# A change to a kernel

A Trainium2 kernel in Tile for eight cores. Each change is traced through the code before it is run; then its result is given, and at the end why.

## The reference

~~~python
import numpy as np
import jax
import jax.numpy as jnp
def _softmax(x, axis=-1):
    return jax.nn.softmax(x, axis=axis)
def _gelu(x):
    return jax.nn.gelu(x, approximate=True)
def _silu(x):
    return jax.nn.silu(x)
def _sigmoid(x):
    return jax.nn.sigmoid(x)
def _layernorm(x, axis=-1, eps=1e-5):
    m = jnp.mean(x, axis=axis, keepdims=True)
    v = jnp.var(x, axis=axis, keepdims=True)
    return (x - m) / jnp.sqrt(v + eps)
def _scatter_add(tgt, idx, src, axis=0):
    return tgt.at[idx].add(src)
def _segment_sum(src, seg, n):
    return jax.ops.segment_sum(src, seg, n)
kernel_name = 'mk_conv_seq_d2_conv_nchw64_9b43a4'
def setup_float32(seed: int = 0):
    np.random.seed(seed)
    _w = jnp.asarray
    def _rec_inputs():
        import jax
        import jax.numpy as jnp
        _gk = jax.random.key(0)
        x = -0.0005207 + 1.001 * jax.random.normal(jax.random.fold_in(_gk, 1), (8, 64, 64, 64), jnp.float32)
        return x
    x = _rec_inputs()
    def _L0_conv_setup():
        import jax, jax.numpy as jnp
        import numpy as np
        INTER = 32
        def conv1x1(x, w, b):
            return jnp.einsum('bchw,oc->bohw', x, w) + b[None, :, None, None]
        key = jax.random.key(0)
        ks = jax.random.split(key, 12)
        B, C, H, W = (8, 64, 64, 64)
        inter = INTER
        s_in = 1.0 / np.sqrt(C)
        s_int = 1.0 / np.sqrt(inter)
        return {'x': jax.random.normal(ks[0], (B, C, H, W), jnp.float32), 'g_w': jax.random.normal(ks[1], (inter, C), jnp.float32) * s_in, 'g_b': jax.random.normal(ks[2], (inter,), jnp.float32) * s_in, 'theta_w': jax.random.normal(ks[3], (inter, C), jnp.float32) * s_in, 'theta_b': jax.random.normal(ks[4], (inter,), jnp.float32) * s_in, 'phi_w': jax.random.normal(ks[5], (inter, C), jnp.float32) * s_in, 'phi_b': jax.random.normal(ks[6], (inter,), jnp.float32) * s_in, 'W_w': jax.random.normal(ks[7], (C, inter), jnp.float32) * s_int, 'W_b': jax.random.normal(ks[8], (C,), jnp.float32) * s_int, 'Wz1_w': jax.random.normal(ks[9], (C, inter), jnp.float32) * s_int, 'Wz1_b': jax.random.normal(ks[10], (C,), jnp.float32) * s_int, 'mb': jax.random.normal(ks[11], (inter, 256), jnp.float32)}
    _L0_conv_all = _L0_conv_setup()
    _L0_conv_in = {k: v for k, v in _L0_conv_all.items() if k in ('g_w', 'g_b', 'theta_w', 'theta_b', 'phi_w', 'phi_b', 'W_w', 'W_b', 'Wz1_w', 'Wz1_b', 'mb', )}
    del _L0_conv_all
    def _L1_conv_setup():
        import jax, jax.numpy as jnp
        import numpy as np
        key = jax.random.key(0)
        k1, k2 = jax.random.split(key)
        B, C, H, W = (8, 64, 64, 64)
        x = jax.random.normal(k1, (B, C, H, W), dtype=jnp.float32)
        stdv = 1.0 / np.sqrt(C)
        weight = jax.random.uniform(k2, (C, C), dtype=jnp.float32, minval=-stdv, maxval=stdv)
        return {'x': x, 'weight': weight}
    _L1_conv_all = _L1_conv_setup()
    _L1_conv_in = {k: v for k, v in _L1_conv_all.items() if k in ('weight', )}
    del _L1_conv_all
    return {
        "x": x,
        "L0_conv_g_w": _L0_conv_in["g_w"],
        "L0_conv_g_b": _L0_conv_in["g_b"],
        "L0_conv_theta_w": _L0_conv_in["theta_w"],
        "L0_conv_theta_b": _L0_conv_in["theta_b"],
        "L0_conv_phi_w": _L0_conv_in["phi_w"],
        "L0_conv_phi_b": _L0_conv_in["phi_b"],
        "L0_conv_W_w": _L0_conv_in["W_w"],
        "L0_conv_W_b": _L0_conv_in["W_b"],
        "L0_conv_Wz1_w": _L0_conv_in["Wz1_w"],
        "L0_conv_Wz1_b": _L0_conv_in["Wz1_b"],
        "L0_conv_mb": _L0_conv_in["mb"],
        "L1_conv_weight": _L1_conv_in["weight"],
    }
def reference_float32(x, L0_conv_g_w, L0_conv_g_b, L0_conv_theta_w, L0_conv_theta_b, L0_conv_phi_w, L0_conv_phi_b, L0_conv_W_w, L0_conv_W_b, L0_conv_Wz1_w, L0_conv_Wz1_b, L0_conv_mb, L1_conv_weight):
    import jax
    import jax.numpy as jnp
    def _L0_conv_ref(x, g_w, g_b, theta_w, theta_b, phi_w, phi_b, W_w, W_b, Wz1_w, Wz1_b, mb):
        import jax, jax.numpy as jnp
        import numpy as np
        INTER = 32
        def conv1x1(x, w, b):
            return jnp.einsum('bchw,oc->bohw', x, w) + b[None, :, None, None]
        b, c, h, w = x.shape
        inter = g_w.shape[0]
        g_x = conv1x1(x, g_w, g_b).reshape(b, inter, -1)
        theta_x = conv1x1(x, theta_w, theta_b).reshape(b, inter, -1)
        phi_x = conv1x1(x, phi_w, phi_b).reshape(b, inter, -1)
        f = jnp.einsum('bcn,bcm->bnm', theta_x, phi_x)
        f_div_C = jax.nn.softmax(f, axis=-1)
        y = jnp.einsum('bnm,bcm->bcn', f_div_C, g_x)
        y = y.reshape(b, inter, h, w)
        W_y = conv1x1(y, W_w, W_b)
        f1 = jnp.einsum('bcn,ck->bnk', phi_x, mb)
        scale = jnp.float32(int(inter) ** (-0.5))
        f_div_C1 = jax.nn.softmax(f1 * scale, axis=-1)
        y1 = jnp.einsum('bnk,ck->bcn', f_div_C1, mb)
        y1 = y1.reshape(b, inter, h, w)
        W_y1 = conv1x1(y1, Wz1_w, Wz1_b)
        return W_y + x + W_y1
    def _L1_conv_ref(x, weight):
        import jax, jax.numpy as jnp
        import numpy as np
        B, C, H, W = x.shape
        N = H * W
        xf = x.reshape(B, C, N)
        g_x = jnp.transpose(xf, (0, 2, 1))
        f = jnp.einsum('bic,bcj->bij', g_x, xf)
        adj = jax.nn.softmax(f, axis=-1)
        support = jnp.einsum('bnc,cd->bnd', g_x, weight)
        y = jnp.einsum('bij,bjc->bic', adj, support)
        y = jnp.transpose(y, (0, 2, 1)).reshape(B, C, H, W)
        return y + x
    def _gn(v, G=32, eps=1e-5):
        B_, C_, H_, W_ = v.shape
        g = v.reshape(B_, G, C_ // G, H_, W_)
        m = jnp.mean(g, axis=(2, 3, 4), keepdims=True)
        s = jnp.var(g, axis=(2, 3, 4), keepdims=True)
        return ((g - m) / jnp.sqrt(s + eps)).reshape(v.shape)
    def _ln_c(v, eps=1e-6):
        m = jnp.mean(v, axis=1, keepdims=True)
        s = jnp.var(v, axis=1, keepdims=True)
        return (v - m) / jnp.sqrt(s + eps)
    def _ln_t(v, eps=1e-5):
        m = jnp.mean(v, axis=-1, keepdims=True)
        s = jnp.var(v, axis=-1, keepdims=True)
        return (v - m) / jnp.sqrt(s + eps)
    def _to_tokens(v):
        B_, C_, H_, W_ = v.shape
        return v.reshape(B_, C_, H_ * W_).transpose(0, 2, 1)
    def _from_tokens(t, like):
        B_, C_, H_, W_ = like.shape
        return t.transpose(0, 2, 1).reshape(B_, C_, H_, W_)
    x = _L0_conv_ref(x, L0_conv_g_w, L0_conv_g_b, L0_conv_theta_w, L0_conv_theta_b, L0_conv_phi_w, L0_conv_phi_b, L0_conv_W_w, L0_conv_W_b, L0_conv_Wz1_w, L0_conv_Wz1_b, L0_conv_mb)
    x = _L1_conv_ref(x, L1_conv_weight)
    return x
_drawn_inputs = setup_float32
def setup_float32(seed=0):
    import zlib
    import numpy as np
    out = dict(_drawn_inputs(seed))
    spreads = {}
    factors = {'L0_conv_phi_b': 2.844}
    for name, (base, spread) in spreads.items():
        noise = np.random.default_rng([zlib.crc32(name.encode()), seed]).standard_normal(out[name].shape)
        drawn = base * np.exp(spread * noise) if base else spread * noise
        out[name] = jnp.asarray(drawn.astype(out[name].dtype))
    for name, factor in factors.items():
        out[name] = (out[name] * factor).astype(out[name].dtype)
    return out
def setup_inputs():
    return {k: jnp.asarray(v).astype(jnp.bfloat16) for k, v in setup_float32(0).items()}
def reference(**inputs):
    out = reference_float32(**{k: v.astype(jnp.float32) for k, v in inputs.items()})
    return jax.tree.map(lambda v: v.astype(jnp.bfloat16), out)
~~~

## The kernel

This version passes the check below.

~~~python
from contextlib import ExitStack
import concourse.bass as bass
import concourse.tile as tile
from concourse import mybir
from concourse.masks import make_identity
BF = mybir.dt.bfloat16
F32 = mybir.dt.float32
AF = mybir.ActivationFunctionType
OP = mybir.AluOpType
AX = mybir.AxisListType
C = 64
N = 4096
CI = 32
NT = 8
NJ = 32
K2 = 85.0
DL = -92.0
LO, HI = 1e-20, 1e25
BLO, BHI = 15.0, 175.0
FORCE = 0
def input_shard_spec():
    return {"x": (("core_a", "core_b", "hbm"), None, None, None)}
def kernel(tc, ins, outs):
    nc = tc.nc
    out = outs[0]
    groups = [list(range(8))]
    scale = float(CI) ** -0.5
    bufs = {"e3": 6, "e2": 14, "es": 10, "et": 2}
    with (
        tc.sbuf_pool(name="const", bufs=1) as cp,
        tc.sbuf_pool(name="work", bufs=2) as wp,
        tc.sbuf_pool(name="epool", bufs=2) as ep,
        tc.psum_pool(name="ps3", bufs=1) as ps3,
        tc.psum_pool(name="ps2", bufs=1) as ps2,
        tc.psum_pool(name="pacc", bufs=1) as pacc,
        tc.psum_pool(name="pm", bufs=2) as pm,
    ):
        ET = mybir.EngineType
        setup = ExitStack()
        setup.enter_context(tc.manual_schedule(engines={ET.PE, ET.Activation, ET.DVE, ET.Pool}))
        xin = ins["x"].rearrange("b c h w -> (b c) (h w)")
        col = lambda n: ins[n].rearrange("(c o) -> c o", o=1)
        tw = cp.tile([32, 65], BF, name="tw")
        pw = cp.tile([32, 65], BF, name="pw")
        YX = cp.tile([128, N], BF, name="YX")
        mbs = cp.tile([128, 256], BF, name="mbs")
        mbc = cp.tile([32, 256], BF, name="mbc")
        wg = cp.tile([32, 64], BF, name="wg")
        w2 = cp.tile([128, 64], BF, name="w2")
        wwst = cp.tile([64, 64], BF, name="wwst")
        bst = cp.tile([128, 4], BF, name="bst")
        ident = cp.tile([128, 128], BF, name="ident")
        onecol = cp.tile([128, 1], BF, name="onecol")
        warm = cp.tile([128, 1], F32, name="warm")
        make_identity(nc, ident[:])
        def loadx(a, b):
            nc.sync.dma_start(out=YX[:, a:b],
                              in_=xin[:, a:b].rearrange("(r p) f -> r p f", r=1).to_broadcast([2, 64, b - a]))
        nc.sync.dma_start(out=tw[:, 0:64], in_=ins["L0_conv_theta_w"][:, :])
        nc.sync.dma_start(out=pw[:, 0:64], in_=ins["L0_conv_phi_w"][:, :])
        loadx(0, 512)
        nc.sync.dma_start(out=tw[:, 64:65], in_=col("L0_conv_theta_b"))
        nc.sync.dma_start(out=pw[:, 64:65], in_=col("L0_conv_phi_b"))
        loadx(512, 1536)
        nc.sync.dma_start(out=wg[:], in_=ins["L0_conv_g_w"][:, :])
        loadx(1536, 2560)
        loadx(2560, N)
        nc.sync.dma_start(out=mbs[96:128, :], in_=ins["L0_conv_mb"][:, :])
        nc.sync.dma_start(out=mbc[:], in_=ins["L0_conv_mb"][:, :])
        junk = cp.tile([128, 512], BF, name="junk")
        nc.vector.memset(junk[:], 0.0)
        nc.vector.memset(warm[:], 0.0)
        nc.scalar.activation(warm[:], warm[:], AF.Exp)
        def heat(k):
            st = ps3.tile([128, 1536], F32, name="st3", tag="s3")
            for _ in range(k):
                nc.tensor.matmul(st[:, 0:512], junk[:, 0:128], junk[:], start=True, stop=True)
        heat(4)
        vg = cp.tile([128, NJ, 33], BF, name="vg")
        vmb = cp.tile([128, 2, 33], BF, name="vmb")
        nc.sync.dma_start(out=wwst[:, 0:32], in_=ins["L0_conv_W_w"][:, :])
        nc.sync.dma_start(out=wwst[:, 32:64], in_=ins["L0_conv_Wz1_w"][:, :])
        for r in range(2):
            pr = slice(r * 64, (r + 1) * 64)
            nc.sync.dma_start(out=w2[pr, :], in_=ins["L1_conv_weight"][:, :])
            nc.sync.dma_start(out=bst[pr, 0:1], in_=col("L0_conv_W_b"))
            nc.sync.dma_start(out=bst[pr, 1:2], in_=col("L0_conv_Wz1_b"))
        nc.sync.dma_start(out=bst[0:32, 2:3], in_=col("L0_conv_g_b"))
        def bank(dt=F32, name="pmt2"):
            return pm.tile([128, 512 if dt == F32 else 1024], dt, name=name, tag="pm")
        TH = cp.tile([128, N], BF, name="TH")
        PH = cp.tile([128, N], BF, name="PH")
        lt = cp.tile([128, 128], BF, name="lt")
        lp = cp.tile([128, 128], BF, name="lp")
        pbias = cp.tile([128, 2], F32, name="pbias")
        nc.vector.memset(pbias[:, 1:2], 0.0)
        eye4 = ident[0:32, 0:32].rearrange("p (r c) -> p r c", r=1).to_broadcast([32, 4, 32])
        e4 = cp.tile([32, 4, 32], BF, name="e4")
        nc.vector.tensor_copy(e4[:], eye4)
        p = bank()
        for r in range(2):
            nc.tensor.matmul(p[r * 64:(r + 1) * 64, 0:128].rearrange("p (r c) -> p r c", r=4), tw[:, 0:64], eye4, start=True, stop=True)
        heat(1)
        nc.vector.tensor_scalar(lt[:], p[:, 0:128], 0.5, None, OP.mult)
        p = bank()
        for r in range(2):
            nc.tensor.matmul(p[r * 64:(r + 1) * 64, 0:128].rearrange("p (r c) -> p r c", r=4), pw[:, 0:64], eye4, start=True, stop=True)
        heat(1)
        nc.vector.tensor_scalar(lp[:], p[:, 0:128], 0.5, None, OP.mult)
        p = bank()
        nc.tensor.matmul(p[:, 0:1], e4[:].rearrange("p r c -> p (r c)"), tw[:, 64:65], start=True, stop=True)
        nc.tensor.matmul(p[:, 1:2], e4[:].rearrange("p r c -> p (r c)"), pw[:, 64:65], start=True, stop=True)
        nc.vector.tensor_copy(pbias[:, 0:1], p[:, 0:1])
        nc.vector.tensor_copy(pbias[96:128, 1:2], p[96:128, 1:2])
        def proj(dst, w, t, eng):
            sl = slice(t * 512, (t + 1) * 512)
            bias = pbias[:, 0:1] if dst is TH else pbias[:, 1:2]
            p = bank()
            nc.tensor.matmul(p[:], w[:], YX[:, sl], start=True, stop=True)
            if eng == "s":
                nc.scalar.activation(dst[:, sl], p[:], AF.Identity, bias=bias)
            else:
                nc.vector.tensor_scalar(dst[:, sl], p[:], bias, None, OP.add)
        gw = cp.tile([128, 32], BF, name="gw")
        def values(t):
            p = bank()
            for j in range(4):
                jj = t * 4 + j
                nc.tensor.matmul(p[:, j * 32:(j + 1) * 32], YX[:, jj * 128:(jj + 1) * 128], gw[:], start=True, stop=True)
            nc.vector.tensor_copy(vg[:, t * 4:(t + 1) * 4, 0:32], p[:, 0:128].rearrange("p (j c) -> p j c", c=32))
        proj(TH, lt, 0, "s")
        proj(PH, lp, 0, "v")
        heat(1)
        wz = cp.tile([128, 128], BF, name="wz")
        bf = cp.tile([128, 4], F32, name="bf")
        zbias = bf[:, 1:2]
        nc.gpsimd.memset(vg[:, :, 32:33], 1.0)
        nc.gpsimd.memset(vmb[:, :, 32:33], 1.0)
        nc.gpsimd.memset(onecol[:], 1.0)
        def setup_g():
            p = bank()
            for r in range(2):
                nc.tensor.matmul(p[r * 64:(r + 1) * 64, 0:32], wg[:], ident[0:32, 0:32], start=True, stop=True)
            nc.vector.tensor_scalar(gw[:], p[:, 0:32], 0.5, None, OP.mult)
        def setup_m():
            p = bank(BF, "pmt")
            nc.tensor.transpose(p[:, 0:32], mbc[:, 0:128], ident[0:32, 0:32])
            nc.tensor.transpose(p[:, 32:64], mbc[:, 128:256], ident[0:32, 0:32])
            nc.tensor.transpose(p[0:64, 64:128], wwst[:], ident[0:64, 0:64])
            nc.vector.tensor_scalar(mbs[96:128, :], mbs[96:128, :], scale, None, OP.mult)
            nc.vector.tensor_copy(vmb[:, :, 0:32], p[:, 0:64].rearrange("p (k c) -> p k c", c=32))
            for h in range(2):
                nc.vector.tensor_copy(wz[0:64, h * 64:(h + 1) * 64], p[0:64, 64:128])
        def setup_b():
            p = bank()
            nc.tensor.matmul(p[:, 0:1], wz[0:32, :], bst[0:32, 2:3], start=True, stop=True)
            nc.vector.tensor_add(bf[:, 0:1], bst[:, 0:1], bst[:, 1:2])
            nc.vector.tensor_add(bf[:, 1:2], bf[:, 0:1], p[:, 0:1])
        for h in range(2):
            nc.gpsimd.tensor_copy(wz[64:128, h * 64:(h + 1) * 64], ident[64:128, 64:128])
        neg = cp.tile([128, 128], BF, name="neg")
        nc.gpsimd.memset(neg[:], -1.0 / 128)
        zd = cp.tile([128, N], BF, name="zd")
        zk = cp.tile([128, N], BF, name="zk")
        zq = cp.tile([128, N], BF, name="zq")
        sel = cp.tile([128, 1], BF, name="sel")
        nc.gpsimd.memset(sel[:], 0.0)
        nc.gpsimd.memset(sel[64:96, :], 1.0)
        half = cp.tile([128, 64], BF, name="half")
        nc.gpsimd.tensor_scalar(half[:], w2[:], 0.5, None, OP.mult)
        wcol = cp.tile([128, NJ], F32, name="wcol")
        cacc = cp.tile([128, NT, 260], F32, name="cacc")
        vc = cp.tile([128, NJ, 65], BF, name="vc")
        nc.gpsimd.memset(vc[:, :, 64:65], 1.0)
        every = cp.tile([128, NT, 8, 260], BF, name="every")
        mine = cp.tile([128, NT, 260], BF, name="mine")
        wbias = cp.tile([128, 1], F32, name="wbias")
        nc.gpsimd.memset(wbias[:], 0.5 * (DL - K2))
        lab = cp.tile([128, NT, 8], F32, name="lab")
        ok4 = cp.tile([128, 4], F32, name="ok4")
        nc.gpsimd.memset(ok4[:], 1.0)
        ball = cp.tile([128, NT, 4], F32, name="ball")
        okf = cp.tile([128, 4], F32, name="okf")
        nc.gpsimd.memset(zk[64:96, :], 1.0)
        nc.gpsimd.memset(zq[96:128, :], 1.0)
        cur = [0]
        live = {k: 0 for k in bufs}
        citems = []
        chains = []
        mustrun = {}
        class Buf:
            def __init__(self, tag, shape, refs):
                while live[tag] >= bufs[tag]:
                    assert citems or mustrun, tag
                    if citems:
                        citems.pop(0)[2]()
                    else:
                        k = min(mustrun)
                        for _, f in mustrun.pop(k):
                            f()
                live[tag] += 1
                self.tag, self.refs = tag, refs
                self.t = ep.tile(shape, BF, name=tag, tag=tag, bufs=bufs[tag])
            def done(self, k=1):
                self.refs -= k
                if self.refs == 0:
                    live[self.tag] -= 1
        def score_tile(width):
            if width == 3:
                return ps3.tile([128, 1536], F32, name="st3", tag="s3")
            return ps2.tile([128, 1024], F32, name="st2", tag="s2")
        acc_of = {}
        def emit_A(n, tiles, width):
            e = Buf("e%d" % width, [128, width * 512], len(tiles))
            st = score_tile(width)
            tall = width == 2 and max(j for _, j in tiles) < NJ
            for b, (t, j) in enumerate(tiles):
                o = st[:, b * 512:(b + 1) * 512]
                qs = slice(t * 512, (t + 1) * 512)
                if j >= NJ:
                    nc.tensor.matmul(o, mbs[96:128, (j - NJ) * 128:(j - NJ + 1) * 128], PH[96:128, qs], start=True, stop=True,
                                     tile_position=(96, 0))
                elif tall:
                    nc.tensor.matmul(o, PH[0:96, j * 128:(j + 1) * 128], TH[0:96, qs], start=True, stop=True)
                else:
                    r = slice(b * 32, b * 32 + 32)
                    nc.tensor.matmul(o, PH[r, j * 128:(j + 1) * 128], TH[r, qs], start=True, stop=True, tile_position=(b * 32, 0))
            w = len(tiles) * 512
            nc.scalar.activation(e.t[:, 0:w], st[:, 0:w], AF.Exp, scale=1.0 / 3 if tall else 1.0)
            def run(start=0):
                for b, (t, j) in list(enumerate(tiles))[start:]:
                    first = t not in acc_of
                    if first and t > 0 and cur[0] == n + LAG:
                        mustrun.setdefault(n + LAG + 1, []).insert(0, (30, lambda: run(b)))
                        return
                    if first:
                        acc_of[t] = pacc.tile([128, 512], F32, name="acc", tag="acc")
                    for it in range(4):
                        off = it * 66 + (33 if j >= NJ else 0)
                        nc.tensor.matmul(acc_of[t][:, off:off + 33], e.t[:, b * 512 + it * 128: b * 512 + (it + 1) * 128],
                                         vmb[:, j - NJ, :] if j >= NJ else vg[:, j, :],
                                         start=first, stop=j == NJ + 1, skip_group_check=True)
                        first = False
                    e.done()
                    if j == NJ + 1:
                        f = epiA(t)
                        f[0]()
                        chains.append([cur[0] + 2, [(264, f[1], 2), (300, f[2], 2), (300, f[3], 2), (250, f[4], 1), (0, f[5], 1)]])
            mustrun.setdefault(n + LAG, []).append((30 + 85 * len(tiles), run))
            return 560 if tall else 400
        def epiA(t):
            av = acc_of[t][:, 0:264].rearrange("p (i k c) -> p (i k) c", i=4, c=33)
            yy = wp.tile([128, 4, 64], BF, name="yy")
            zsq = wp.tile([128, 512], BF, name="zsq")
            qs = slice(t * 512, (t + 1) * 512)
            def s0():
                rl = wp.tile([128, 8, 1], F32, name="rl")
                nc.vector.tensor_copy(lab[:, t, :], av[:, :, 32])
                nc.vector.reciprocal(rl[:], av[:, :, 32:33])
                nc.vector.tensor_tensor(yy[:].rearrange("p i (k c) -> p (i k) c", c=32), av[:, :, 0:32],
                                        rl[:].to_broadcast([128, 8, 32]), OP.mult)
            def s1():
                p = bank(BF, "pmt")
                for it in range(4):
                    nc.tensor.transpose(p[0:64, it * 128:(it + 1) * 128], yy[:, it, :], ident[:])
                nc.vector.tensor_copy(YX[0:64, qs], p[0:64, 0:512])
            def s2():
                p = bank()
                nc.tensor.matmul(p[:], wz[:], YX[:, qs], start=True, stop=True)
                nc.vector.tensor_scalar(zd[:, qs], p[:], zbias, None, OP.add)
                nc.gpsimd.tensor_copy(zk[0:64, qs], zd[0:64, qs])
                nc.gpsimd.tensor_copy(zq[0:64, qs], zd[0:64, qs])
                nc.vector.tensor_mul(zsq[:], zd[:, qs], zd[:, qs])
            def s3():
                p = bank()
                nc.tensor.matmul(p[:], neg[:], zsq[:], start=True, stop=True)
                nc.vector.tensor_copy(zq[64:96, qs], p[64:96, :])
                nc.vector.tensor_copy(zk[96:128, qs], p[96:128, :])
            def s4():
                p = bank()
                for it in range(4):
                    j = t * 4 + it
                    nc.tensor.matmul(p[:, it * 64:(it + 1) * 64], zd[:, j * 128:(j + 1) * 128], half[:], start=True, stop=True)
                    nc.tensor.matmul(p[:, 256 + it:257 + it], zq[:, j * 128:(j + 1) * 128], sel[:], start=True, stop=True)
                nc.vector.tensor_copy(vc[:, t * 4:(t + 1) * 4, 0:64], p[:, 0:256].rearrange("p (j c) -> p j c", c=64))
                nc.vector.tensor_copy(ball[:, t, :], p[:, 256:260])
            def s5():
                nc.scalar.activation(wcol[:, t * 4:(t + 1) * 4], ball[:, t, :], AF.Exp, bias=wbias[:], scale=-0.5)
                new_units(t)
                done_z[0] += 1
            return [s0, s1, s2, s3, s4, s5]
        done_z = [0]
        cqueue = []
        got = {t: 0 for t in range(NT)}
        pend = []
        class Unit:
            def __init__(self, t, u, sym):
                self.t, self.u, self.sym = t, u, sym
                self.e = [None] * 4
                self.d = [None] * 4
        def new_units(t):
            if t < NT - 1:
                us = [Unit(t, t, False)]
                for u in range(t):
                    us += [Unit(t, u, True)] if t < NT - 2 or u < 2 else [Unit(t, u, False), Unit(u, t, False)]
            else:
                rest, seq = list(cqueue), []
                fill = [Unit(t, u, False) for u in range(t + 1)]
                cqueue.clear()
                for u in range(t):
                    mine_u = [q for q in rest if u in (q[1].t, q[1].u)]
                    rest = [q for q in rest if u not in (q[1].t, q[1].u)]
                    seq += mine_u
                    if len(mine_u) < 4 and u > 0:
                        seq += [[cur[0] + 2, fill[0], k] for k in range(4)]
                        fill = fill[1:]
                    seq += [[cur[0] + 2, Unit(u, t, False), 0]]
                    seq += [[cur[0] + 2, seq[-1][1], k] for k in range(1, 4)]
                seq += [[cur[0] + 2, v, k] for v in fill for k in range(4)]
                cqueue.extend(seq)
                return
            for v in us:
                for k in range(4):
                    cqueue.append([cur[0] + 2, v, k])
        def emit_C(n, tiles, width):
            sym = tiles[0][0].sym
            kk = 128 if sym else 96
            e = Buf("e%d" % width, [128, width * 512], sum(5 if sym else 1 for _ in tiles))
            st = score_tile(width)
            for b, (v, k) in enumerate(tiles):
                j = v.u * 4 + k
                nc.tensor.matmul(st[:, b * 512:(b + 1) * 512], zk[0:kk, j * 128:(j + 1) * 128],
                                 zq[0:kk, v.t * 512:(v.t + 1) * 512], start=True, stop=True)
            w = len(tiles) * 512
            nc.scalar.activation(e.t[:, 0:w], st[:, 0:w], AF.Exp, bias=K2 if sym else DL)
            ready = []
            for b, (v, k) in enumerate(tiles):
                v.e[k] = (e, b)
                if not sym:
                    v.d[k] = (e, b)
                if k == 3:
                    ready.append(v)
            def scale_e():
                for b, (v, k) in enumerate(tiles):
                    if v.d[k] is None:
                        d = Buf("es", [128, 512], 1)
                        w = wcol[:, v.u * 4 + k:v.u * 4 + k + 1]
                        if v.d[k] is None:
                            (nc.gpsimd if k % 2 else nc.vector).tensor_scalar(d.t[:], e.t[:, b * 512:(b + 1) * 512], w, w, OP.mult, OP.mult)
                            v.d[k] = (d, 0)
                            e.done()
            if sym:
                for v, k in tiles:
                    v.fix = getattr(v, "fix", []) + [scale_e]
                mustrun.setdefault(n + LAG, []).append((0, scale_e))
            for v in ready:
                items(v, n + LAG)
            return 263 * len(tiles) + 30
        def add(t, p):
            got[t] += 1
            if got[t] == 1:
                nc.vector.tensor_copy(cacc[:, t, :], p[:, 0:260])
            elif got[t] < NT:
                nc.vector.tensor_tensor(cacc[:, t, :], p[:, 0:260], cacc[:, t, :], OP.add)
            else:
                f = epiC(t, p)
                f[0]()
                chains.append([cur[0] + 2, [(140, f[1], 1), (0, f[2], 1)]])
        def items(v, ready):
            tmp = {}
            def direct(h):
                if h == 0:
                    if v.sym:
                        for f in v.fix:
                            f()
                    tmp["d"] = bank()
                p = tmp["d"]
                for k in (2 * h, 2 * h + 1):
                    d, b = v.d[k]
                    for it in range(4):
                        nc.tensor.matmul(p[:, it * 65:(it + 1) * 65], d.t[:, b * 512 + it * 128: b * 512 + (it + 1) * 128],
                                         vc[:, v.u * 4 + k, :], start=k == 0 and it == 0, stop=k == 3, skip_group_check=True)
                    d.done()
                if h == 1:
                    add(v.t, p)
            def trans(it):
                if it == 0:
                    tmp["et"] = Buf("et", [128, 4, 512], 1)
                if it % 2 == 0:
                    tmp["p"] = bank(BF, "pmt")
                o = tmp["p"][:, (it % 2) * 512:(it % 2) * 512 + 512]
                for k in range(4):
                    e, b = v.e[k]
                    nc.tensor.transpose(o[:, k * 128:(k + 1) * 128], e.t[:, b * 512 + it * 128: b * 512 + (it + 1) * 128], ident[:])
                    e.done()
                if it % 2 == 1:
                    for i in (it - 1, it):
                        w = wcol[:, v.t * 4 + i: v.t * 4 + i + 1]
                        nc.vector.tensor_scalar(tmp["et"].t[:, i, :], tmp["p"][:, (i % 2) * 512:(i % 2) * 512 + 512], w, w,
                                                OP.mult, OP.mult)
            def mirrored(h):
                if h == 0:
                    tmp["m"] = bank()
                p = tmp["m"]
                for it in (2 * h, 2 * h + 1):
                    for k in range(4):
                        nc.tensor.matmul(p[:, k * 65:(k + 1) * 65], tmp["et"].t[:, it, k * 128:(k + 1) * 128],
                                         vc[:, v.t * 4 + it, :], start=it == 0 and k == 0, stop=it == 3, skip_group_check=True)
                if h == 1:
                    tmp["et"].done()
                    add(v.u, p)
            def put(f, *hs):
                for h in hs:
                    citems.append([ready, 270, lambda h=h: f(h)])
            if v.sym:
                put(trans, 0, 1)
                if pend:
                    put(pend.pop(), 0, 1)
                put(trans, 2, 3)
                put(direct, 0, 1)
                pend.append(mirrored)
            else:
                put(direct, 0, 1)
                if pend:
                    put(pend.pop(), 0, 1)
        def send(cc, t, n):
            recv = cc.sems[t]
            inc = cc.remote_dma_broadcast_einops(every[:, t, :, 0:n], mine[:, t, 0:n], remote_sem=recv, repeat="R p f -> S p R f")
            cc.wait_inc(recv, inc, acquire=[every[:, t]])
            ov = out.rearrange("r c h w -> c r (h w)")
            for a in range(2):
                nc.sync.dma_start(out=ov[:, :, t * 512 + a * 256: t * 512 + (a + 1) * 256],
                                  in_=every[a * 64:(a + 1) * 64, t, :, 0:256])
        def in_range(dst, src, n, lo, hi):
            ok = wp.tile([128, 64], F32, name="ok")
            nc.vector.tensor_scalar(ok[:, 0:n], src, lo, None, OP.is_ge)
            nc.vector.scalar_tensor_tensor(ok[:, 0:n], src, hi, ok[:, 0:n], OP.is_le, OP.mult)
            nc.vector.tensor_reduce(dst, ok[:, 0:n], AX.X, OP.min)
        sent = [0]
        def epiC(t, acc):
            yo = wp.tile([128, 2, 2, 64], BF, name="yo")
            def s0():
                sm = wp.tile([128, 260], F32, name="csum")
                nc.vector.tensor_tensor(sm[:], acc[:, 0:260], cacc[:, t, :], OP.add)
                av = sm[:].rearrange("p (i c) -> p i c", c=65)
                rl = wp.tile([128, 4, 1], F32, name="rlc")
                nc.vector.reciprocal(rl[:], av[:, :, 64:65])
                for a in range(2):
                    nc.vector.tensor_tensor(yo[:, :, a, :], av[:, 2 * a:2 * a + 2, 0:64],
                                            rl[:, 2 * a:2 * a + 2].to_broadcast([128, 2, 64]), OP.mult)
                dst = mine[:, t, 256:260] if t == NT - 1 else ok4[:]
                nc.vector.scalar_tensor_tensor(ok4[:], av[:, :, 64], 1e-38, ok4[:], OP.is_ge, OP.mult)
                nc.vector.scalar_tensor_tensor(dst, av[:, :, 64], 1e36, ok4[:], OP.is_le, OP.mult)
            def s1():
                p = bank(BF, "pmt")
                for h in range(2):
                    nc.tensor.transpose(p[:, h * 128:(h + 1) * 128], yo[:, h].rearrange("p a c -> p (a c)"), ident[:])
                for a in range(2):
                    pr = slice(a * 64, (a + 1) * 64)
                    nc.vector.tensor_tensor(mine[pr, t, 0:256], p[pr, 0:256],
                                            zd[pr, t * 512 + a * 256: t * 512 + (a + 1) * 256], OP.add)
            def s2():
                send(cc, t, 260 if t == NT - 1 else 256)
            return [s0, s1, s2]
        LAG = 2
        aq = [(t, j) for t in range(NT) for j in range(NJ + 2)]
        for n, f in [(0, setup_g), (0, lambda: proj(PH, lp, 1, "v")), (1, lambda: values(0)), (1, lambda: proj(PH, lp, 2, "v")),
                     (2, lambda: values(1)), (2, lambda: proj(PH, lp, 3, "v")), (3, lambda: values(2)),
                     (4, lambda: proj(PH, lp, 4, "v")), (4, lambda: values(3)), (5, lambda: proj(PH, lp, 5, "v")), (5, lambda: values(4)),
                     (6, lambda: proj(PH, lp, 6, "v")), (7, lambda: values(5)), (8, lambda: proj(PH, lp, 7, "v")),
                     (8, lambda: values(6)), (9, lambda: values(7)), (10, setup_m), (11, setup_b)] + [
                     (int(13.6 * t) - 4, lambda t=t: proj(TH, lt, t, "v")) for t in range(1, NT)]:
            mustrun.setdefault(n, []).append((430, f))
        setup.close()
        credit, prev = 0.0, 900
        n = 0
        with (
            tc.collective(replica_groups=groups, shared_outs=[every[:]], sems=8) as cc,
            tc.manual_schedule(engines={mybir.EngineType.PE, mybir.EngineType.Activation, mybir.EngineType.DVE}),
        ):
            checked = False
            while aq or cqueue or citems or chains or mustrun or pend:
                cur[0] = n
                width = 3 if n % 2 == 0 else 2
                most = width if aq else 2
                ntile = 0
                can_c = bool(cqueue) and cqueue[0][0] <= n
                if aq and (width == 3 or not can_c or len(aq) <= 3):
                    tiles, aq = aq[:width], aq[width:]
                    credit -= emit_A(n, tiles, width)
                    ntile = len(tiles)
                elif can_c:
                    tiles = []
                    while cqueue and len(tiles) < most and cqueue[0][0] <= n and (not tiles or cqueue[0][1].sym == tiles[0][0].sym):
                        q = cqueue.pop(0)
                        tiles.append((q[1], q[2]))
                    credit -= emit_C(n, tiles, width)
                    ntile = len(tiles)
                credit += prev
                prev = ntile * 427 + 51 if ntile else 500
                for cost, f in mustrun.pop(n, []):
                    f()
                    credit -= cost
                for c in list(chains):
                    if c[0] <= n:
                        cost, f, gap = c[1].pop(0)
                        f()
                        credit -= cost
                        c[0] = n + gap
                        if not c[1]:
                            chains.remove(c)
                backlog = len(citems)
                while citems and citems[0][0] <= n and credit > (-800 if not aq and len(cqueue) < 12 else 135 if backlog < 12 else 0 if backlog < 24 else -270):
                    cost, f = citems.pop(0)[1:]
                    f()
                    credit -= cost
                for _ in range(2):
                    if len(aq) > 68 and credit > 300 and not citems:
                        nc.tensor.matmul(bank()[:], junk[:, 0:128], junk[:], start=True, stop=True)
                        credit -= 270
                credit = min(credit, 150)
                if pend and not aq and not cqueue and not citems:
                    f = pend.pop()
                    citems.extend([n + 1, 270, lambda h=h: f(h)] for h in range(2))
                if not checked and done_z[0] == NT:
                    checked = True
                    in_range(okf[:, 0:1], lab[:].rearrange("p t k -> p (t k)"), NT * 8, LO, HI)
                    in_range(okf[:, 1:2], ball[:].rearrange("p t k -> p (t k)"), NT * 4, -BHI, -BLO)
                    nc.vector.tensor_scalar(ok4[:], ok4[:], okf[:, 0:1], okf[:, 1:2], OP.mult, OP.mult)
                n += 1
        pf = bank()
        fr = cp.tile([1, 8], mybir.dt.int32, name="fr")
        gsum = cp.tile([128, 1], BF, name="gsum")
        nc.vector.tensor_reduce(gsum[:], every[:, NT - 1, :, 256:260], AX.XY, OP.min)
        nc.tensor.matmul(pf[0:1, 0:1], gsum[:], onecol[:], start=True, stop=True)
        nc.vector.tensor_copy(fr[0:1, 0:1], pf[0:1, 0:1])
        good = nc.values_load(fr[0:1, 0:1], min_val=0, max_val=128)
        with tc.If(good < 128 + FORCE):
            fin = zk
            def attend(q, nk, keys, vals, w, acc):
                mx = wp.tile([128, 9], F32, name="mx")
                ks = min(512, nk)
                nch = nk // ks
                for k in range(nch):
                    p = score_tile(2 + k % 2)
                    nc.tensor.matmul(p[:, 0:ks], q, keys[:, k * ks:(k + 1) * ks], start=True, stop=True)
                    nc.vector.tensor_reduce(mx[:, k:k + 1], p[:, 0:ks], mybir.AxisListType.X, OP.max)
                nc.vector.tensor_reduce(mx[:, 8:9], mx[:, 0:nch], mybir.AxisListType.X, OP.max)
                nc.vector.tensor_scalar(mx[:, 8:9], mx[:, 8:9], -1.0, None, OP.mult)
                for k in range(nch):
                    p = score_tile(2 + k % 2)
                    nc.tensor.matmul(p[:, 0:ks], q, keys[:, k * ks:(k + 1) * ks], start=True, stop=True)
                    e = ep.tile([128, 1536], BF, name="e3", tag="e3", bufs=bufs["e3"])
                    nc.scalar.activation(e[:, 0:ks], p[:, 0:ks], AF.Exp, bias=mx[:, 8:9])
                    pt = bank(BF, "pmt")
                    for b in range(ks // 128):
                        nc.tensor.transpose(pt[:, b * 128:(b + 1) * 128], e[:, b * 128:(b + 1) * 128], ident[:])
                    et = ep.tile([128, 1536], BF, name="e3", tag="e3", bufs=bufs["e3"])
                    nc.vector.tensor_copy(et[:, 0:ks], pt[:, 0:ks])
                    for b in range(ks // 128):
                        j = k * (ks // 128) + b
                        nc.tensor.matmul(acc[:, 0:w], et[:, b * 128:(b + 1) * 128], vals[:, j, :], start=j == 0, stop=j == nk // 128 - 1)
            with tc.For_i(0, NJ, 1) as i:
                qs = bass.ds(i * 128, 128)
                xt = wp.tile([128, 2, 128], BF, name="xt")
                yx = wp.tile([128, 128], BF, name="yx")
                yv = wp.tile([128, 64], BF, name="yv")
                nc.vector.tensor_copy(xt[:, 0, :], TH[:, qs])
                nc.vector.tensor_copy(xt[:, 1, :], PH[:, qs])
                nc.vector.tensor_copy(yx[64:128, :], YX[64:128, qs])
                for h, (q, nk, keys, vals) in enumerate([(xt[0:32, 0, :], N, PH[0:32, :], vg),
                                                         (xt[96:128, 1, :], 256, mbs[96:128, :], vmb)]):
                    acc = pacc.tile([128, 512], F32, name="acc", tag="acc")
                    attend(q, nk, keys, vals, 33, acc)
                    rl = wp.tile([128, 1], F32, name="rs")
                    nc.vector.reciprocal(rl[:], acc[:, 32:33])
                    nc.vector.tensor_scalar(yv[:, h * 32:(h + 1) * 32], acc[:, 0:32], rl[:], None, OP.mult)
                p = bank(BF, "pmt")
                nc.tensor.transpose(p[0:64, 0:128], yv[:], ident[:])
                nc.vector.tensor_copy(yx[0:64, :], p[0:64, 0:128])
                p = bank()
                nc.tensor.matmul(p[:, 0:128], wz[:], yx[:], start=True, stop=True)
                zt = wp.tile([128, 128], BF, name="zt")
                nc.vector.tensor_scalar(zt[:], p[:, 0:128], zbias, None, OP.add)
                nc.vector.tensor_copy(zd[:, qs], zt[:])
                p = bank()
                nc.tensor.matmul(p[:, 0:64], zt[:], half[:], start=True, stop=True)
                nc.vector.tensor_copy(vc[:, bass.ds(i, 1), 0:64], p[:, 0:64].rearrange("p (o c) -> p o c", o=1))
            with tc.For_i(0, NJ, 1) as i:
                qs = bass.ds(i * 128, 128)
                zt = wp.tile([128, 128], BF, name="zt")
                nc.vector.tensor_copy(zt[:], zd[:, qs])
                acc = pacc.tile([128, 512], F32, name="acc", tag="acc")
                attend(zt[0:64, :], N, zd[0:64, :], vc, 65, acc)
                rl = wp.tile([128, 1], F32, name="rs")
                nc.vector.reciprocal(rl[:], acc[:, 64:65])
                y2 = wp.tile([128, 2, 64], BF, name="y2")
                for h in range(2):
                    nc.vector.tensor_scalar(y2[:, h, :], acc[:, 0:64], rl[:], None, OP.mult)
                p = bank(BF, "pmt")
                nc.tensor.transpose(p[:, 0:128], y2[:].rearrange("p h c -> p (h c)"), ident[:])
                nc.vector.tensor_tensor(fin[:, qs], p[:, 0:128], zt[:], OP.add)
            for t in range(NT):
                for a in range(2):
                    pr = slice(a * 64, (a + 1) * 64)
                    nc.vector.tensor_copy(mine[pr, t, 0:256], fin[pr, t * 512 + a * 256:t * 512 + (a + 1) * 256])
            with tc.collective(replica_groups=groups, shared_outs=[every[:]], sems=8) as cc:
                for t in range(NT):
                    send(cc, t, 256)
~~~

## The check

Each version is built for the chip and then run in the instruction-level simulator with its race detector on. The run must end, and the outputs must be finite and agree with the reference within bounds. A version can fail by a data race, a semaphore race, a deadlock, NaN or inf, wrong values, a read of memory that it has not written, or a refusal by the build. The simulator fills memory that was never written with NaN and refuses most reads of bytes that still belong to an earlier tile. Tile gives a tile its slot at its first write; tiles of one tag take their slots in the order in which the code first writes them, while other ready work may be reordered; a deadlock over slots is found when the kernel is built.

## Change 1, to the kernel above

~~~diff
--- before.py
+++ after.py
@@ -314,7 +314,10 @@
                     if len(mine_u) < 4 and u > 0:
                         seq += [[cur[0] + 2, fill[0], k] for k in range(4)]
                         fill = fill[1:]
-                    seq += [[cur[0] + 2, Unit(u, t, False), 0]]
+                    both = u in (1, 3)
+                    if both:
+                        fill = [v for v in fill if v.u != u]
+                    seq += [[cur[0] + 2, Unit(t, u, True) if both else Unit(u, t, False), 0]]
                     seq += [[cur[0] + 2, seq[-1][1], k] for k in range(1, 4)]
                 seq += [[cur[0] + 2, v, k] for v in fill for k in range(4)]
                 cqueue.extend(seq)
~~~

### Trace

1. The diff has one hunk, in the last-tile branch of `new_units` (t = 7).
   - `both` is true for u = 1 and 3.
   - For those u, entries of `fill` with `v.u == u` are dropped.
   - The queued unit becomes `Unit(7, u, True)` in place of `Unit(u, 7, False)`.
   - Touched: `cqueue`, `got`, tags `es`, `et`, `e2`, `e3`, the `pm` banks, `cacc`, and, through `epiC`, `mine`, `every` and `cc.sems`.

2. Are the operands of a symmetric unit (7,u) ready? `emit_C` with `sym` reads `zk[0:128]` for u and `zq[0:128]` for 7. `s2` and `s3` write those rows, with the one-rows from the setup memsets. `scale_e` reads `wcol` of u and `trans` reads `wcol` of 7; `s5` writes both before calling `new_units(7)`. `pend.append(mirrored)` is drained by a later `put` or by `if pend and not aq and not cqueue and not citems`. This closes.

3. Row counts: `add` starts `epiC` when `got[t]` reaches NT = 8, so each row needs exactly 8 adds. Rows 1 and 3 lose their direct unit and gain `add(v.u, p)` from `mirrored`, so they stay at 8. Row 7 needs each u of 0..7 once. The question is whether the filter runs too late: the line `seq += [[cur[0] + 2, fill[0], k] ...]` precedes it in the same trip.

4. What is left in `cqueue` when `new_units(7)` runs decides `len(mine_u)`.
   - A tiles go out 3 on even n, and 2 on odd n when no C is ready.
   - Tile t's last chunk at n leads to `s5` at n+11: run at n+2, then chain steps at +4, +6, +8, +10, +11. Its units are ready at n+13.
   - Last chunks for t = 0..6 come at n = 13, 26, 44, 60, 80, 100, 122.
   - C tiles of t = 5 (24 of them) run on odd n from 113 to 135. Those of t = 6 are ready at 135.
   - A has emitted 271 tiles after n = 144. At 145, `len(aq) <= 3` sends the last. `new_units(7)` therefore comes at 156.

5. C tiles of t = 6 consumed by then: n = 137, 139, 141, 143 give 8; n = 146..156 give 22 (emission precedes the chains). That is 30 of 44. The order is (6,6), (6,0), (6,1), (6,2), (2,6), (6,3), (3,6), (6,4), and so on. The first 28 finish everything involving 0 to 3 except tile 7's units. What remains is two tiles of (6,4), then (4,6), (6,5), (5,6).

6. The loop by hand:
   - u = 0: no fill.
   - u = 1: `mine_u` is empty, so (7,0) is taken. The filter removes (7,1), and (7,1,True) is queued.
   - u = 2: empty, so `fill[0]` is (7,2).
   - u = 3: empty, so `fill[0]` is now (7,3), which is queued as a non-symmetric unit. The filter then finds nothing to remove, and (7,3,True) is queued as well.
   - u = 4 has 6 entries and u = 5 has 8, so no fill is taken. u = 6 has 0 and takes (7,4).
   - The tail is (7,5), (7,6), (7,7).

   An early `Buf` pop could move 156 by a step or two; with 26 to 30 consumed, u = 3 still has fewer than 4 entries.

7. Row 7 therefore gets nine adds: 0, 1, 2, 3, 3 again, 4, 5, 6, 7. The eighth, from (7,6), starts `epiC(7)` without the diagonal block and sends. On the ninth, `got` is 9, `got[t] < NT` is false, and `else` runs `epiC(7)` again. This second result uses `cacc` without (7,6), with block 3 doubled, and includes the diagonal. Since z·z dominates the softmax, the last value written may be close to right.

8. The second `send(cc, 7, 260)` broadcasts again into `every[:, 7]` on all cores, with the same `cc.sems[7]`. On a peer, the first `wait_inc` releases output DMAs that read `every[..., 7, ...]`. No printed line makes the sender's second broadcast wait for a peer's reads. The Trainium skill's DMA page says that nothing orders DMAs except a wait on a completion semaphore. The remote write and the peer's read are thus unordered, as are the two broadcasts into the same bytes.

9. The same semaphore also takes a second round of increments. One core's second broadcast could help meet a peer's first wait while another core's first is still missing. That is a semaphore race beside the data race. The internals of `remote_dma_broadcast_einops` and `wait_inc` are not printed.

10. Other places: `et` and `es` use the existing `Buf` limits, and nothing grows in space. The two outputs of tile 7 through `mine` stay within local tracking.

11. Weighing: unit (7,3) is certainly queued twice, so tile 7 is certainly finished and sent twice. Most likely met first is the remote write over `every[:, 7]` against unordered reads. The semaphore race on `cc.sems[7]` comes next, then wrong values. The forecast is a data race.

Verdict before the run: it fails with a data race (chance of passing: 4 in 100).

### Result

The version produced NaN or inf.

~~~text
concourse.bass_interp.WorkerFailure: Worker process crashed during simulation: 1 (exit code 1), 2 (exit code 1), 3 (exit code 1), 4 (exit code 1), 6 (exit code 1), 7 (exit code 1), 8 (exit code 1)
Worker 1 raised bass_rust.NonfiniteError: rlc_4655 has 576 nonfinite elements, 3.515625%
(The other workers' errors are in this exception's `raised`, and on stderr.)
~~~

## Trying a fix

Steps 6 and 7 found the fault. `rlc_4655` is `epiC`'s reciprocal: without the diagonal block, denominators of row 7 likely underflow to zero. 3.515625% equals 18 of its 512 values; how 576 is counted is not shown. The filter must precede every take from `fill`.

~~~diff
--- before.py
+++ after.py
@@ -306,5 +306,5 @@
             else:
                 rest, seq = list(cqueue), []
-                fill = [Unit(t, u, False) for u in range(t + 1)]
+                fill = [Unit(t, u, False) for u in range(t + 1) if u not in (1, 3)]
                 cqueue.clear()
                 for u in range(t):
@@ -316,6 +316,4 @@
                         fill = fill[1:]
                     both = u in (1, 3)
-                    if both:
-                        fill = [v for v in fill if v.u != u]
                     seq += [[cur[0] + 2, Unit(t, u, True) if both else Unit(u, t, False), 0]]
                     seq += [[cur[0] + 2, seq[-1][1], k] for k in range(1, 4)]
~~~

`fill` now holds 0, 2, 4, 5, 6 and 7, so row 7 gets eight adds, (7,7) last, and one send. At most six takes occur, so `fill[0]` exists. Rows 1 and 3 keep eight. The new risk is the order: `mirrored` of (7,1) completes row 1 two items before row 2, and two `epiC` chains in one step could both want the one free `pm` bank while an item is half done. The credit makes that unlikely. A pass is expected. Chance of passing: 80 in 100.

The patched version passed the check.

The run bears out that the early filter ends the failure; it does not isolate underflow, and the patched version was not run on a chip. "3.515625% equals 18 of its 512 values" misreads the count: it is 576 of 16384, which likely counts a read of `rl` broadcast to [128, 2, 64], with nine denominators repeated 64 times. The patch cures the fault and gives up nothing: both symmetric units stay.

## Why change 1 failed

The deciding rule is in the code: `got[t]` counts adds, not which blocks arrived. Before the change `fill` alone held each block of row 7, exactly once and with (7,7) last, so the eighth add always came with the diagonal (7,7) in the sum. That block supplies exp(|z|²/2 − 92), the one term that keeps such a denominator in fp32's normal range.

On a chip only the checker objects to this inf: `1e-38, ok4[:], OP.is_ge` zeroes `ok4` for such rows, the zero persists through the second finish, and `tc.If(good < 128 + FORCE)` recomputes everything. Not run; the duplicate send is a separate matter.

The trace in hindsight. Step 7 went wrong after reaching the cause. It weighed only the second result: "the last value written may be close to right". It assumed that the first, partial denominator was harmless. `DL = -92.0`, the −|z_q|²/2 built by `neg` and `zq[64:96, qs]`, and the reciprocal in `s0` point to underflow, before any send of tile 7.

Step 11 therefore ranked the faults wrongly: `s0` runs at once, while `send` comes later in the chain.

The schedule in steps 4 to 6 recounts correctly: 272 A tiles, `new_units(7)` at 156, 30 of 44 tiles taken, and the double entry of (7,3).

Steps 8 and 9 name a second `send(cc, 7, 260)` on `cc.sems[7]`. The fault is plausible, but no run reached it, and the patched version sends tile 7 once there. Step 8 speaks of `wait_inc` as what releases the output DMAs; it only declares a count, which this core's later uses of the acquired buffer wait for. The races that steps 8 and 9 describe do not turn on that.

To carry over. When a work list feeds a finish triggered by a count, check that every item is queued exactly once and that each exclusion precedes any draw that could take the excluded item; then evaluate the finish on the partial sum, here a softmax denominator without its dominant term.
